# A change to a kernel

A Trainium2 kernel in raw Bass. Each change is traced through the code before it is run; then its result is given, and at the end why.

## The inputs

From the reference program:

~~~python
kernel_name = 'mk_cond_seq_d4_seqx_r4_fd4b12'
~~~

The reference program's inputs, by name, type and shape:

~~~text
x: float32 [8, 512, 256]
cond_256: float32 [8, 64]
L0_cond_attn_gamma_w: float32 [256, 64]
L0_cond_attn_beta_w: float32 [256, 64]
L0_cond_W_q: float32 [256, 256]
L0_cond_W_k: float32 [256, 256]
L0_cond_W_v: float32 [256, 256]
L0_cond_W_o: float32 [256, 256]
L0_cond_attn_alpha_w: float32 [256, 64]
L0_cond_ffn_gamma_w: float32 [256, 64]
L0_cond_ffn_beta_w: float32 [256, 64]
L0_cond_gate_w: float32 [1024, 256]
L0_cond_hidden_w: float32 [1024, 256]
L0_cond_out_w: float32 [256, 1024]
L0_cond_out_b: float32 [256]
L0_cond_ffn_alpha_w: float32 [256, 64]
L1_cond_norm_w: float32 [256, 64]
L1_cond_up_w: float32 [2048, 256]
L1_cond_down_w: float32 [256, 1024]
L2_cond_Wd: float32 [128, 256]
L2_cond_bd: float32 [128]
L2_cond_Wu: float32 [256, 128]
L2_cond_bu: float32 [256]
L2_cond_Wdd: float32 [32768, 64]
L2_cond_bdd: float32 [32768]
L2_cond_Wdu: float32 [32768, 64]
L2_cond_bdu: float32 [32768]
L3_cond_weight: float32 [256]
L3_cond_bias: float32 [256]
L3_cond_lin_w: float32 [256, 64]
L3_cond_lin_b: float32 [256]
~~~

## The kernel

This version passes the check below. Parts that the changes do not touch are left out, as marked.

~~~python
from contextlib import ExitStack
import numpy as np
import concourse.bass as bass
from concourse import mybir
F32 = mybir.dt.float32
F32R = mybir.dt.float32r
BF16 = mybir.dt.bfloat16
ALU = mybir.AluOpType
ACT = mybir.ActivationFunctionType
AX = mybir.AxisListType
P = 128
B, T, D = 8, 512, 256
HEADS, HD = 16, 16
NC = 64
FF = 1024
BN = 128
TT = T // P
KC = D // P
FC = FF // P
G = 4
# ... lines 21 to 27 stand in the diff
ROUND = 1.5 * 2.0 ** 23
HYPER = 2 * BN * D // 2
SLICE = HYPER // B
HN = 256
AG, AB, FG, FB, L1S = range(5)
NV = 5
# ... lines 34 to 36 left out
class Mark:
    def __init__(self, counter, section, at):
        self.counter, self.section, self.at = counter, section, at
class Counter:
    def __init__(self, prog, sem, step):
        self.prog, self.sem, self.step, self.n, self.pre = prog, sem, step, 0, 0
    def mark(self):
        self.n += self.step
        return Mark(self, self.prog.section, self.n)
class Slot:
    def __init__(self, prog, name):
        self.name, self.free = name, []
# ... lines 49 to 51 left out
        self.trips, self.items, self.start, self.total, self.left = trips, {}, {}, {}, {}
class Engine:
    def __init__(self, prog, name, sem):
        self.prog, self.name = prog, name
        self.counter = Counter(prog, sem, 1)
        self.carrier = prog.carrier if name in ("pool", "sp") else None
    def __call__(self, fn, after=(), mark=None, carried=False):
# ... lines 59 to 65 left out
    def mark(self):
        if self.last[2] is None:
            self.last[2] = self.counter
            return self.counter.mark()
        return Mark(self.last[2], self.prog.section, self.last[2].n)
    def wait(self, *marks):
        self.prog.section.items.setdefault(self.name, []).append([None, list(marks), None, True])
    def play(self, e):
        for c in [self.counter] + [c for c in self.prog.counters if c.step != 1 and self.name == "sp"]:
            if c.pre:
                e.sem_inc(c.sem, c.pre)
        for section in self.prog.sections:
            items = section.items.get(self.name, [])
            if section.trips:
                for c, n in section.start.items():
                    if n:
                        e.wait_ge(c.sem, c.pre + n)
# ... lines 83 to 87 left out
    def play_items(self, e, items, section, i):
        seen = {}
        for fn, marks, raised, carried in items:
# ... lines 91 to 103 left out
            for c, at in need.items():
# ... lines 105 to 107 left out
                e.wait_ge(c.sem, i * section.total[c] + (c.pre + at) if section.trips else c.pre + at)
                if section.trips and (self.carrier is not None or carried):
                    e.sem_inc(self.prog.carrier, 1)
            if fn is not None:
                ins = fn(e, i)
                if raised is not None:
                    ins.then_inc(raised.sem, raised.step)
class Program:
    def __init__(self, nc, ctx):
        self.nc, self.ctx = nc, ctx
        self.slots, self.counters = [], []
        self.carrier = ctx.enter_context(nc.semaphore("carrier"))
        self.sections = [Section(0)]
        self.section = self.sections[0]
    def sem(self, name):
        return self.ctx.enter_context(self.nc.semaphore(name))
    def engine(self, name):
        e = Engine(self, name, self.sem(f"done_{name}"))
        self.counters.append(e.counter)
        return e
    def dma_counter(self, name):
        c = Counter(self, self.sem(f"dma_{name}"), 16)
        self.counters.append(c)
        return c
# ... lines 132 to 137 left out
        self.section = s
        for slot in self.slots:
# ... lines 140 to 146 left out
        for slot in self.slots:
            s.left[slot.name] = [m for m in slot.free if isinstance(m, Mark)]
        self.sections.append(Section(0))
        self.section = self.sections[-1]
        for slot in self.slots:
            slot.free = s.left[slot.name]
def weave(*flows):
    live = [[f[0], f[1], f[2] if len(f) > 2 else 10 ** 6] for f in flows]
    while live:
        for f in list(live):
            for _ in range(f[1]):
                if next(f[0], END) is END:
                    f[2] = 0
                    break
            f[2] -= 1
            if f[2] <= 0:
                live.remove(f)
def take(flow, n):
    for _ in range(n):
        next(flow, None)
def run(flow):
    for _ in flow:
        pass
def cond_seq(nc, x, cond_t, vec_t, row_t, wqk_t, wv_t, wo_t, wg_t, wh_t, wout_t, out_b, wup_t, wdown_t,
             hyper, wd_t, bdd_t, wu_t, bdu_t, bd, bu, lin_b, ln_w, ln_b, out):
    with ExitStack() as ctx:
        prog = Program(nc, ctx)
# ... lines 174 to 176 left out
        qk_dram = dram("qk_parts", (2, 3, D, T), BF16)
        rows_dram = dram("rows", (B, NR * D), F32)
        hyper_dram = dram("hyper_out", (2 * B, HYPER), F32)
        mid_dram = dram("mid", (B, P, TT, D), F32)
        def sb(name, shape, dt=F32, on=ctx):
            return on.enter_context(nc.sbuf_tensor(name, shape, dt))
        psum = ctx.enter_context(nc.psum_tensor("psum", [P, 8, 512], F32))
        bank = [prog.slot(f"bank{k}") for k in range(8)]
        def mm(out_, lhs, rhs, start, stop, after=(), **kw):
            pe(lambda e, i: e.matmul(out_, lhs, rhs, start=start, stop=stop, **kw), after)
        def transpose(out_, in_, ident_, after=()):
            pe(lambda e, i: e.transpose(out_, in_, ident_), after)
        def activation(out_, in_, func, after=(), **kw):
            act(lambda e, i: e.activation(out_, in_, func, **kw), after)
            return act.mark()
        def copy(eng, out_, in_, after=()):
            if eng is act:
                return activation(out_, in_, ACT.Copy, after)
            eng(lambda e, i: e.tensor_copy(out_, in_), after)
            return eng.mark()
        def tt(eng, out_, a, b, op, after=()):
            eng(lambda e, i: e.tensor_tensor(out_, a, b, op), after)
            return eng.mark()
        def ts(eng, out_, a, s1, s2, op0, op1, after=()):
            eng(lambda e, i: e.tensor_scalar(out_, a, s1, s2, op0, op1), after)
            return eng.mark()
        def dma(counter, dst, src, after=()):
            def start(e, i):
                return e.dma_start(dst(i) if callable(dst) else dst, src(i) if callable(src) else src)
            return sp(start, after, mark=counter)
        def f32(ap):
            return ap.bitcast(F32)
        def fp32_terms(high, low, w_high, w_low):
            return ((high, w_high), (high, w_low), (low, w_high))
        ident = sb("ident", [P, P])
        ident16 = sb("ident16", [P, P], BF16)
        ones = sb("ones", [P, P])
        mhalf = sb("mhalf", [P, TT])
        zero = sb("zero", [P, 1])
        rounds = sb("rounds", [P, 2])
        vecs = sb("vecs", [P, NV * KC, B])
        vec = sb("vec", [P, NV * KC])
        hyper_lhs = sb("hyper_lhs", [P, 32])
        down_mean = sb("down_mean", [P, 1])
        bc = sb("bc", [P, 3, D])
# ... lines 222 to 236 left out
        QS = sb("QS", [P, HEADS, T], BF16, big)
        KS = sb("KS", [P, HEADS, T], BF16, big)
        Hh = sb("Hh", [P, KC, T], F32R, big)
        Hl = sb("Hl", [P, KC, T], F32R, big)
        H = sb("H", [P, KC * T], F32, big)
        XN = H[:, :].rearrange("p (t d) -> p t d", t=TT)
        XA = sb("XA", [P, TT, D], F32, big)
        X1 = sb("X1", [P, TT, D], F32, big)
        VA = sb("VA", [P, TT, HEADS, 2 * HD], F32, big)
        MR = sb("MR", [3 * G, T], BF16, big)
        NM = sb("NM", [P, NG, TT, G], F32, big)
        NMs = sb("NMs", [P, TT, 3, G], F32, big)
        NMr = sb("NMr", [P, TT, G], F32, big)
        NM16 = sb("NM16", [P, TT, G], BF16, big)
        ss = sb("ss", [P, TT], F32, big)
        rms = sb("rms", [P, 2, TT], F32, big)
        rec = sb("rec", [P, TT, G], F32, big)
# ... lines 254 to 256 left out
        def split_pair(name, chunks, n):
            high = sb(name + "_high", [P, chunks, n], F32R, big)
            with ExitStack() as s:
                whole = sb(name + "_whole", [P, chunks, n], F32, s)
            return high, sb(name + "_low", [P, chunks, n], F32R, big), whole
        WQKh, WQKl, WQK = split_pair("WQK", KC, 2 * D)
        WVh, WVl, WV = split_pair("WV", KC, D)
        WOh, WOl, WO = split_pair("WO", KC, D)
        WGh, WGl, WG = split_pair("WG", KC, FF)
        WHh, WHl, WH = split_pair("WH", KC, FF)
        WOUTh, WOUTl, WOUT = split_pair("WOUT", FC, D)
        WUPh, WUPl, WUP = split_pair("WUP", KC, 2 * FF)
        WDN = sb("WDN", [P, FC, D], BF16, big)
        base = nc.sbuf_base
        with ExitStack() as s:
# ... lines 272 to 280 stand in the diff
            Q16 = sb("Q16", [P, 2, FF], BF16, s)
            QT16 = sb("QT16", [P, 2, FC, P], BF16, s)
        sb("hold_first", [P, 2 * G * T], F32, big)
        with ExitStack() as s:
            OA = sb("OA", [P, 2, T], F32, s)
            ON = sb("ON", [P, TT, D], F32, s)
            OTh = sb("OTh", [P, KC, T], F32R, s)
            OTl = sb("OTl", [P, KC, T], F32R, s)
        with ExitStack() as s:
            TAB = sb("TAB", [P, (NV + 3) * D], F32, s)
            DW = sb("DW", [P, FC * D], F32, s)
        with ExitStack() as s:
            SG = sb("SG", [P, 2, T], F32, s)
            PP = sb("PP", [P, 2, T], F32, s)
            PPh = sb("PPh", [P, 2, T], F32R, s)
# ... lines 296 to 310 stand in the diff
        dma(c_in, TAB[0:NC, 0:NV * D], vec_t)
        tables_in = dma(c_in, TAB[0:NC, NV * D:(NV + 3) * D], row_t)
        slot["XA_ready"] = dma(c_x, XA[:, :, :], x[0].rearrange("(t p) d -> p t d", p=P))
        def load_weights(name, whole, src, queue=sp):
            src = src.rearrange("(c p) n -> p c n", p=P)
            return queue(lambda e, i: e.dma_start(whole, src), mark=c_w[name])
        arrived = {"qk": load_weights("qk", WQK[:, :, :], wqk_t), "v": load_weights("v", WV[:, :, :], wv_t)}
        for n, v in enumerate((lin_b, ln_w, ln_b, out_b)):
            rowv_in = dma(c_rowv, ROWV[0:B, n * D:(n + 1) * D], v.partition_broadcast(B))
        def split_weights(name, high, low, whole, there):
            h2, l2, w2 = (w[:, :, :].rearrange("p c n -> p (c n)") for w in (high, low, whole))
            m_high = copy(act, h2, w2, [there])
            return tt(dve, l2, w2, f32(h2), ALU.subtract, [m_high])
        for t in range(TT):
            pool(lambda e, i, t=t: e.memset(VA[:, t, :, HD:2 * HD], 1.0))
        va_init = pool.mark()
        dve(lambda e, i: e.memset(KS[STACK:STACK + 3, :, :], 1.0))
        ones_there = dve.mark()
        copy(dve, hyper_lhs[0:NC, 0:B], cond2[0:NC, :], [tables_in, const])
        hyper_ready = copy(dve, hyper_lhs[NC:P, B:2 * B], cond2[NC:P, :])
        for v in range(NV * KC):
# ... lines 332 to 335 left out
            mm(psum[0:B, 6 + k, 0:n], cond2[0:NC, :], TAB[0:NC, NV * D + 512 * k:NV * D + 512 * k + n], True, True)
        m_tab = pe.mark()
        m_v = copy(dve, vecs[:, :, :].rearrange("p v b -> p (v b)"), psum[:, 0, 0:NV * KC * B], [m_vec])
        m_v = ts(dve, vecs[:, L1S * KC:(L1S + 1) * KC, :], vecs[:, L1S * KC:(L1S + 1) * KC, :], 1.0, None,
                 ALU.add, ALU.bypass, [m_v])
        slot["vec"].free = [m_v]
# ... lines 342 to 348 stand in the diff
                    free = slot["H"].free if t == 0 else []
                    dve(lambda e, i, t=t: e.tensor_tensor_reduce(
                        out=XN[:, t, :], in0=src[:, t, :], in1=src[:, t, :], scale=1.0, scalar=0.0,
                        op0=ALU.mult, op1=ALU.add, accum_out=ss[:, t:t + 1]), src_ready[t] + free + slot["ss"].free)
# ... lines 353 to 391 stand in the diff
            return dve.mark()
        def next_batch(i):
            return 0 if i is None else (i + 1) % B
        def load_next():
            slot["XA_ready"] = dma(c_x, XA[:, :, :], lambda i: x[bass.ds(next_batch(i), 1)].rearrange("o (t p) d -> p (o t) d", p=P)
                        if i is not None else x[0].rearrange("(t p) d -> p t d", p=P), slot["XA"].free)
        def norm_next(banks):
            mv = load_vec(next_batch, slot["vec"].free)
            readers = []
            act.wait(mv)
# ... lines 402 to 439 stand in the diff
                    t = 2 * th + t2
                    k = 0
# ... lines 442 to 455 stand in the diff
        ring_at = [0]
        def ring():
            k = RING[ring_at[0] % len(RING)]
            ring_at[0] += 1
            return k
        def maxima(h, th, k):
# ... lines 462 to 469 stand in the diff
            r = dve.mark()
            bank[k].free = bank[k + 1].free = [r]
            slot["nm"] = r
        def maxima_parts(g):
            m = slot["nm"]
            left = NM[:, g, :, :]
            for part in range(3):
                m = copy(dve, NM16[:, :, :], left, [m] + slot["NMs"].free)
                m = copy(dve, NMs[:, :, part, :], NM16[:, :, :], [m])
                if part < 2:
                    m = tt(dve, NMr[:, :, :], left, NM16[:, :, :], ALU.subtract, [m])
                    left = NMr[:, :, :]
            return m
        def maxima_rows(g, k, m):
            for t in range(TT):
                transpose(psum[0:3 * G, k, t * P:(t + 1) * P], NMs[:, t, :, :].rearrange("p q j -> p (q j)"), ident[:, :],
                          [m] + bank[k].free)
            m = pe.mark()
            slot["NMs"].free = [m]
            m = activation(MR[:, :], psum[0:3 * G, k, :], ACT.Copy, [m] + slot["MR"].free)
            bank[k].free = [m]
            for part in range(3):
                r = STACK + part
# ... lines 493 to 511 stand in the diff
                       ready + (bank[7].free if kc == 0 else []) + ["V_ready"], tile_position=(0, 32 * j))
                m = pe.mark()
                slot[f"PR{pr}"].free = [m]
# ... lines 515 to 526 stand in the diff
                m = pe.mark()
                slot[f"OA{b}"].free = [m]
                o = psum[:, k, :].rearrange("p (t j d) -> p t j d", t=TT, j=G)
                dve(lambda e, i: e.reciprocal(rec[:, :, :], o[:, :, :, HD]), [m])
                m = dve.mark()
                dst = ON[:, :, g * G * HD:(g + 1) * G * HD].rearrange("p t (j d) -> p t j d", j=G)
                r4 = rec[:, :, :].unsqueeze(3).broadcast_to([P, TT, G, HD])
                m = tt(dve, dst, o[:, :, :, 0:HD], r4, ALU.mult, [m] + (slot["ON"].free if g == 0 else []))
                bank[k].free = [m]
                return m
# ... lines 537 to 543 stand in the diff
                return m
            pend, evac, parts = None, None, None
            for step in range(HEADS):
                g, kc = divmod(step, G)
                pr = kc % 2
                lead = step + LEAD
                scores(G * g, kc, pr, 0)
# ... lines 551 to 560 stand in the diff
                        evac = (pend[0], group_out(pend[0], m))
                done = scores(G * g + 3, kc, pr, 3)
                if parts is not None:
                    maxima_rows(*parts[0:1], ring(), parts[1])
                    parts = None
                if lead < HEADS:
                    maxima(lead, 1, 2)
                    if lead % G == G - 1:
                        parts = (lead // G, maxima_parts(lead // G))
                pend = (g, kc, pr, [done])
                yield
# ... lines 572 to 580 stand in the diff
                for t in range(TT):
                    transpose(psum[:, tb[c], t * P:(t + 1) * P], ON[:, t, c * P:(c + 1) * P], ident[:, :],
                              slot["ON_ready"] + bank[tb[c]].free)
                m = pe.mark()
                mh = activation(OTh[:, c, :], psum[:, tb[c], :], ACT.Copy, [m] + slot["OT"].free)
                ml = tt(dve, OTl[:, c, :], psum[:, tb[c], :], f32(OTh[:, c, :]), ALU.subtract, [mh])
                bank[tb[c]].free = [ml]
            slot["ON"].free = [m]
            yield
            for th in range(2):
                bk = ob[th]
                for t2 in range(2):
                    t = 2 * th + t2
                    k = 0
                    for kc in range(KC):
                        for h, w in fp32_terms(OTh, OTl, WOh, WOl):
                            mm(psum[:, bk, t2 * D:(t2 + 1) * D], h[:, kc, t * P:(t + 1) * P], w[:, kc, :], k == 0, k == 5,
                               [ml] + (bank[bk].free if t2 == 0 else []) if k == 0 else ())
                            k += 1
                m = pe.mark()
                yield
                al = bc[:, R_ALPHA_A:R_ALPHA_A + 1, :].broadcast_to([P, 2, D])
                dst = ON[:, 2 * th:2 * th + 2, :]
                m2 = tt(dve, dst, psum[:, bk, :].rearrange("p (t d) -> p t d", t=2), al, ALU.mult,
                        [m] + slot["ON"].free + slot["bc_ready"])
                bank[bk].free = [m2]
                x1 = X1[:, 2 * th:2 * th + 2, :]
                m2 = tt(dve, x1, x1, dst, ALU.add, [m2] + slot["X1_ready"])
                slot["X1_tile"][2 * th] = slot["X1_tile"][2 * th + 1] = [m2]
            slot["OT"].free = [m]
            slot["ON"].free = [m2]
            yield
        def swiglu():
            ready = slot["H_tile"][TT - 1]
            pend = None
            def out_products(f, b, ready_):
                for t in range(TT):
                    bk = 4 + t // 2
                    k = 0
                    for h, w in fp32_terms(PPh, PPl, WOUTh, WOUTl):
                        mm(psum[:, bk, (t % 2) * D:(t % 2 + 1) * D], h[:, b, t * P:(t + 1) * P], w[:, f, :],
                           f == 0 and k == 0 and t % 2 == 0, f == FC - 1 and k == 2, ready_ + (bank[bk].free if f == 0 else []),
# ... lines 623 to 626 left out
                return m
            for f in range(FC):
                b = f % 2
                gb, hb = 2 * b, 2 * b + 1
                cols = slice(f * P, (f + 1) * P)
                marks = []
# ... lines 633 to 639 stand in the diff
                    marks.append(pe.mark())
                m = activation(SG[:, b, :], psum[:, gb, :], ACT.Silu, [marks[0]] + slot[f"SG{b}"].free)
                bank[gb].free = [m]
                m = tt(dve, PP[:, b, :], SG[:, b, :], psum[:, hb, :], ALU.mult, [m, marks[1]] + slot[f"PP{b}"].free)
                bank[hb].free = [m]
                slot[f"SG{b}"].free = [m]
                mh = activation(PPh[:, b, :], PP[:, b, :], ACT.Copy, [m] + slot[f"PX{b}"].free)
                ml = tt(dve, PPl[:, b, :], PP[:, b, :], f32(PPh[:, b, :]), ALU.subtract, [mh])
                slot[f"PP{b}"].free = [ml]
                if pend is not None:
# ... lines 650 to 656 stand in the diff
                dst = PP[:, th, :].rearrange("p (t d) -> p t d", t=2)
                m2 = tt(dve, dst, psum[:, 4 + th, :].rearrange("p (t d) -> p t d", t=2), al, ALU.mult,
                        [m] + slot[f"PP{th}"].free)
                bank[4 + th].free = [m2]
                x1 = X1[:, 2 * th:2 * th + 2, :]
                m2 = tt(dve, x1, x1, dst, ALU.add, [m2] + slot["X1_ready"])
                slot[f"PP{th}"].free = [m2]
                slot["X1_tile"][2 * th] = slot["X1_tile"][2 * th + 1] = [m2]
                yield
            slot["bc"].free = [m2]
            yield
        def geglu():
            pend = None
            def down(t, b, ready_):
# ... lines 671 to 676 left out
                m = copy(act, QT16[:, b, :, :].rearrange("p f t -> p (f t)"), tb, [m] + slot[f"QT16{b}"].free)
                bank[4].free = [m]
                return m
            def finish(t, b, ready_):
                for f in range(FC):
                    mm(psum[:, 5, 0:D], QT16[:, b, f, :], WDN[:, f, :], f == 0, f == FC - 1, ready_ + bank[5].free)
                m = pe.mark()
                slot[f"QT16{b}"].free = [m]
                dve(lambda e, i: e.scalar_tensor_tensor(out=X1[:, t, :], in0=psum[:, 5, 0:D], scalar=quant[:, b, 2:3],
                                                        in1=X1[:, t, :], op0=ALU.mult, op1=ALU.add), [m])
                m = dve.mark()
                bank[5].free = [m]
                slot[f"quant{b}"].free = [m]
# ... lines 690 to 695 stand in the diff
                    gb, vb = 2 * (pair % 2), 2 * (pair % 2) + 1
                    pair += 1
                    marks = []
                    ready = slot["H_tile"][t]
                    for bk, off in ((gb, FF), (vb, 0)):
                        cols = slice(off + hf * 512, off + hf * 512 + 512)
                        k = 0
                        for kc in range(KC):
                            for h, w in fp32_terms(Hh, Hl, WUPh, WUPl):
                                mm(psum[:, bk, :], h[:, kc, t * P:(t + 1) * P], w[:, kc, cols], k == 0, k == 5,
                                   ready + bank[bk].free if k == 0 else ())
                                k += 1
                        marks.append(pe.mark())
# ... lines 709 to 726 left out
                m = activation(hv, hv, ACT.Identity, [m], scale=quant[:, b, 3:4], bias=rounds[:, 0:1])
                m = activation(Q16[:, b, :], hv, ACT.Identity, [m] + slot[f"Q16{b}"].free, scale=1.0, bias=rounds[:, 1:2])
                slot[f"HV{b}"].free = [m]
                last = (t, b, [m])
            slot["Hparts"].free = [marks[1]]
            finish(*older)
            yield
            m = down(*last)
            yield
            m = finish(last[0], last[1], [m])
            there = dma(c_mid, lambda i: mid_dram[bass.ds(i, 1)].rearrange("o p t d -> (o p) t d"), X1[:, :, :], [m])
            slot["X1"].free = [there]
            yield
# ... lines 740 to 750 stand in the diff
                m = pe.mark()
                slot["HW"].free = [m]
                if q + 1 < quarters:
                    hyper_load(q + 1)
                m = copy(act, HO[:, :], psum[:, bk, 0:HN], [m] + slot["HO"].free)
                bank[bk].free = [m]
                for j in range(G):
                    dma(c_ho, lambda i, q=q, j=j: hyper_dram[:, bass.ds(i * SLICE + (q * G + j) * HN, HN)],
                        HO[32 * j:32 * j + 2 * B, :], [m])
                slot["HO"].free = [Mark(c_ho, prog.section, c_ho.n)]
                yield
        slot["H_tile"] = [[] for _ in range(TT)]
        slot["X1_tile"] = [[] for _ in range(TT)]
        slot["mrow"] = {}
        run(norm_next((0, 1)))
        for name, whole, src in (("o", WO[:, :, :], wo_t), ("gate", WG[:, :, :], wg_t), ("hidden", WH[:, :, :], wh_t),
                                 ("out", WOUT[:, :, :], wout_t), ("up", WUP[:, :, :], wup_t),
                                 ("down", DW[:, :].rearrange("p (c n) -> p c n", c=FC), wdown_t)):
# ... lines 769 to 775 stand in the diff
        tt(dve, rows[:, 2 * D:3 * D], psum[0:B, 6, D:2 * D], rowv[:, 3 * D:4 * D], ALU.mult)
        m_rows = tt(dve, rows[:, 3 * D:4 * D], psum[0:B, 7, 0:D], rowv[:, 0:D], ALU.add)
        bank[6].free = bank[7].free = [m_rows]
        m = activation(rows[:, 3 * D:4 * D], rows[:, 3 * D:4 * D], ACT.Tanh, [m_rows])
        m = tt(dve, rows[:, 3 * D:4 * D], rows[:, 3 * D:4 * D], rowv[:, 2 * D:3 * D], ALU.add, [m])
        m = tt(dve, rows[:, 3 * D:4 * D], rows[:, 3 * D:4 * D], rowv[:, D:2 * D], ALU.mult, [m])
        m = tt(dve, rows[:, 3 * D:4 * D], rows[:, 3 * D:4 * D], rowv[:, 2 * D:3 * D], ALU.add, [m])
        rows_there = dma(c_in, rows_dram, rows, [m])
        slot["X1"].free = [rows_there]
        sp.wait(rows_there)
# ... lines 786 to 789 left out
        weights_ready = split_weights("up", WUPh, WUPl, WUP, arrived["up"])
        dve(lambda e, i: e.tensor_reduce(quant[:, 0, 0:1], DW[:, :], AX.X, ALU.add, apply_absolute_value=True),
# ... lines 792 to 795 left out
        m = ts(dve, down_mean[:, :], psum[:, 3, 0:1], 1.0 / (D * FF), 1e-5, ALU.mult, ALU.max, [m])
        dve(lambda e, i: e.reciprocal(quant[:, 0, 1:2], down_mean[:, :]), [m])
        m = dve.mark()
        m = ts(dve, DW[:, :], DW[:, :], quant[:, 0, 1:2], ROUND, ALU.mult, ALU.add, [m])
        m = ts(dve, DW[:, :], DW[:, :], ROUND, 1.0, ALU.subtract, ALU.min, [m])
# ... lines 801 to 807 stand in the diff
        load_next()
        slot["bc_ready"] = [dma(c_bc, bc[:, :, :], lambda i: rows_dram[bass.ds(i, 1), 0:3 * D]
                                .rearrange("o (r d) -> o r d", r=3).broadcast_to([P, 3, D]), slot["bc"].free)]
# ... lines 811 to 844 stand in the diff
        raw = [sb(f"raw{k}", [P, 2, D]) for k in range(2)]
        wb = [sb(f"wb{k}", [P, 2, D]) for k in range(2)]
        wbh = [sb(f"wbh{k}", [P, 2, D], F32R) for k in range(2)]
        wbl = [sb(f"wbl{k}", [P, 2, D], F32R) for k in range(2)]
        dn = [sb(f"dn{k}", [P, T]) for k in range(2)]
        dnh = [sb(f"dnh{k}", [P, T], F32R) for k in range(2)]
        dnl = [sb(f"dnl{k}", [P, T], F32R) for k in range(2)]
# ... lines 852 to 867 left out
        for e in (pe, act, dve, pool, sp):
            e.wait(*everything)
# ... lines 870 to 881 left out
        def l2l3(k):
# ... lines 883 to 889 left out
            for kc in range(KC):
                dma(n, raw[k][:, 0, kc * BN:(kc + 1) * BN],
                    lambda i, kc=kc: hyper_dram[bass.ds(at(i) + kc * B, 1), 0:HYPER // 2]
                    .rearrange("o (p n) -> (o p) n", p=P))
                dma(n, raw[k][64 * kc:64 * kc + 64, 1, :],
                    lambda i, kc=kc: hyper_dram[bass.ds(at(i) + kc * B, 1), HYPER // 2:HYPER]
# ... lines 896 to 903 left out
            mh = activation(wbh[k][:, :, :], wb[k][:, :, :], ACT.Copy, [m] + s2[f"wbp{k}"].free)
            w_ready = tt(dve, wbl[k][:, :, :], wb[k][:, :, :], f32(wbh[k][:, :, :]), ALU.subtract, [mh])
            s2[f"wb{k}"].free = [w_ready]
            for c in range(KC):
# ... lines 908 to 912 left out
                mh = activation(xth[k][:, c, :], psum[:, bk, :], ACT.Copy, [m] + s2[f"xt{k}"].free)
# ... lines 914 to 931 left out
            mh = activation(dnh[k][:, :], dn[k][:, :], ACT.Copy, [m] + s2[f"dnp{k}"].free)
            ml = tt(dve, dnl[k][:, :], dn[k][:, :], f32(dnh[k][:, :]), ALU.subtract, [mh])
# ... lines 934 to 973 left out
        sp.wait(*[Mark(c, prog.sections[0], c.n) for c in c_y])
# ... lines 975 to 1028 left out
~~~

## The check

Each version is built for the chip and then run in the instruction-level simulator with its race detector on. The run must end, and the outputs must be finite and agree with the reference within bounds. A version can fail by a data race, a semaphore race, a deadlock, NaN or inf, wrong values, a read of memory that it has not written, or a refusal by the build. The simulator fills memory that was never written with NaN and refuses most reads of bytes that still belong to an earlier tile.

## Change 1, to the kernel above

~~~diff
--- before.py
+++ after.py
@@ -21,7 +21,7 @@
 NG = HEADS // G
 STACKED = ((0, 0, 1, 1, 0, 2), (0, 1, 0, 1, 2, 0))
 STACK = len(STACKED[0]) * HD
-LEAD = 6
+LEAD = 8
 SOFTMAX_SCALE = 0.25
 RMS_EPS, LN_EPS = 1e-6, 1e-5
 DELTA_SCALE = 0.1
@@ -272,9 +272,11 @@
             PR = sb("PR", [P, 2, G, T], F32, s)
         with ExitStack() as s:
             QT = sb("QT", [P, 2, 3, T], BF16, s)
-            QR = sb("QR", [P, 2, T], F32, s)
+            QR = sb("QR", [P, T], F32, s)
+            Gh = sb("Gh", [P, KC, T], F32R, s)
+            Gl = sb("Gl", [P, KC, T], F32R, s)
         with ExitStack() as s:
-            sb("hold_queries", [P, 5 * T], F32, s)
+            sb("hold_queries", [P, 4 * T], F32, s)
             ROWV = sb("ROWV", [P, 4 * D], F32, s)
         with ExitStack() as s:
             HV = sb("HV", [P, 2, FF], F32, s)
@@ -296,15 +298,15 @@
             PPl = sb("PPl", [P, 2, T], F32R, s)
         sb("hold_second", [P, 8 * T], F32, big)
         slot = {n: prog.slot(n) for n in
-                ("QS", "KS", "H", "Hparts", "XA", "X1", "VA", "MR", "NMs", "ss", "rms", "rec", "vec", "bc",
+                ("QS", "KS", "H", "Hparts", "Gparts", "QR", "XA", "X1", "VA", "MR", "NMs", "ss", "rms", "rec", "vec", "bc",
                  "HW", "HO", "QT0", "QT1", "PR0", "PR1", "HV0", "HV1", "Q160", "Q161", "QT160", "QT161",
                  "OA0", "OA1", "ON", "OT", "SG0", "SG1", "PP0", "PP1", "PX0", "PX1", "quant0", "quant1",
-                 "qk_dram", "mid_dram")}
+                 "qk_dram0", "qk_dram1")}
         c_in, c_rowv, c_x, c_res, c_bc, c_hw, c_ho, c_m, c_mid, c_out = (
             prog.dma_counter(n) for n in ("in", "row_vectors", "x", "residual", "rows", "hyper", "hyper_out", "maxima", "mid", "out"))
         c_w = {n: prog.dma_counter("w_" + n) for n in ("qk", "v", "o", "gate", "hidden", "out", "up", "down")}
         c_qk = [prog.dma_counter(f"qk_out{k}") for k in range(2)]
-        c_stack = prog.dma_counter("stacks")
+        c_stack = [prog.dma_counter(f"stacks{k}") for k in range(2)]
         cond2 = HO[:, 0:B]
         dma(c_in, cond2[0:NC, :], cond_t)
         dma(c_in, cond2[NC:P, :], cond_t)
@@ -342,7 +344,8 @@
         slot["VA"].free = [va_init]
         bank[0].free = [m_v]
         slot["HO"].free = [m_tab, hyper_ready]
-        def norm(src, src_ready, src_reader, gamma, beta, banks):
+        def norm(src, src_ready, src_reader, gamma, beta, banks, to="H"):
+            high, low = {"H": (Hh, Hl), "G": (Gh, Gl)}[to]
             inv = {}
             for th in range(TT // 2):
                 for t in (2 * th, 2 * th + 1):
@@ -353,39 +356,41 @@
                 two = slice(2 * th, 2 * th + 2)
                 m = ts(pool, rms[:, 0, two], ss[:, two], 1.0 / D, RMS_EPS, ALU.mult, ALU.add,
                        [dve.mark()] + slot["rms"].free)
-                inv[2 * th] = inv[2 * th + 1] = tt(pool, rms[:, 1, two], rms[:, 0, two], mhalf[:, two], ALU.pow, [m])
-                ss_read = m
+                inv[th] = tt(pool, rms[:, 1, two], rms[:, 0, two], mhalf[:, two], ALU.pow, [m])
+            slot["ss"].free = [m]
+            yield
+            up = {}
+            for th in range(TT // 2):
+                for t in (2 * th, 2 * th + 1):
+                    m = ts(dve, XN[:, t, :], src[:, t, :], rms[:, 1, t:t + 1], None, ALU.mult, ALU.bypass, [inv[th]])
+                bk = banks[th]
+                for c in range(KC):
+                    for t2 in range(2):
+                        transpose(psum[:, bk, c * D + t2 * P:c * D + t2 * P + P], XN[:, 2 * th + t2, c * P:(c + 1) * P],
+                                  ident[:, :], [m] + bank[bk].free)
+                up[th] = pe.mark()
                 yield
-            slot["ss"].free = [ss_read]
-            pend = None
-            def low(t, whole):
-                m = tt(dve, Hl[:, :, t * P:(t + 1) * P], XN[:, t, :].rearrange("p (c t) -> p c t", c=KC),
-                       f32(Hh[:, :, t * P:(t + 1) * P]), ALU.subtract, [whole] + slot["Hparts"].free)
-                slot["H_tile"][t] = [m]
-                return m
-            for t in range(TT):
-                m = ts(dve, XN[:, t, :], src[:, t, :], rms[:, 1, t:t + 1], None, ALU.mult, ALU.bypass, [inv[t]])
-                slot["rms"].free = [m]
-                src_reader += [m]
-                bk = banks[t % 2]
+            slot["rms"].free = [m]
+            src_reader += [m]
+            for th in range(TT // 2):
+                bk = banks[th]
+                tokens = slice(2 * th * P, (2 * th + 2) * P)
+                whole = XN[:, 2 * th:2 * th + 2, :]
                 for c in range(KC):
-                    transpose(psum[:, bk, c * P:(c + 1) * P], XN[:, t, c * P:(c + 1) * P], ident[:, :],
-                              [m] + bank[bk].free)
-                up = pe.mark()
-                for dst, free in ((Hh[:, :, t * P:(t + 1) * P], slot["Hparts"].free),
-                                  (XN[:, t, :].rearrange("p (c t) -> p c t", c=KC), [])):
-                    for c in range(KC):
-                        b = vec[:, beta * KC + c:beta * KC + c + 1] if beta is not None else zero[:, :]
-                        md = activation(dst[:, c, :], psum[:, bk, c * P:(c + 1) * P], ACT.Identity, [up] + free,
-                                        scale=vec[:, gamma * KC + c:gamma * KC + c + 1], bias=b)
-                bank[bk].free = [md]
-                if pend is not None:
-                    low(*pend)
-                pend = (t, md)
+                    g = vec[:, gamma * KC + c:gamma * KC + c + 1]
+                    b = vec[:, beta * KC + c:beta * KC + c + 1] if beta is not None else None
+                    seen = psum[:, bk, c * D:(c + 1) * D]
+                    mh = activation(high[:, c, tokens], seen, ACT.Identity, [up[th]] + slot[to + "parts"].free,
+                                    scale=g, bias=zero[:, :] if b is None else b)
+                    ts(dve, whole[:, c, :], seen, g, b, ALU.mult, ALU.bypass if b is None else ALU.add, [up[th]])
+                mw = dve.mark()
+                bank[bk].free = [mh, mw]
+                ml = tt(dve, low[:, :, tokens], whole, f32(high[:, :, tokens]), ALU.subtract,
+                        [mh, mw] + slot[to + "parts"].free)
+                slot["H_tile"][2 * th] = slot["H_tile"][2 * th + 1] = [ml]
                 yield
-            slot["vec_read"] = md
-            slot["H"].free = [low(*pend)]
-            yield
+            slot["vec_read"] = [mh, mw]
+            slot["H"].free = [ml]
         def load_vec(index, after):
             dve(lambda e, i: e.tensor_copy(vec[:, :], vecs[:, :, bass.ds(index(i), 1)].rearrange("p v o -> p (v o)")),
                 after)
@@ -402,38 +407,41 @@
             for _ in norm(XA, [[slot["XA_ready"]]] * TT, readers, AG, AB, banks):
                 yield
             slot["XA"].free = readers[-1:]
-            slot["vec"].free = [slot["vec_read"]]
-        def qkv_next(banks):
-            ready = slot["H_tile"][TT - 1]
-            for n, m4 in enumerate((0, 2, 1, 3)):
+            slot["H_next"] = slot["H_tile"][TT - 1]
+            slot["vec"].free = slot["vec_read"]
+        def qk_next(half, banks):
+            for n, wq in enumerate((0, 1)):
+                m4 = wq * KC + half
                 bk = banks[n % 2]
                 cols = slice(m4 * P, (m4 + 1) * P)
                 k = 0
                 for kc in range(KC):
                     for w, h in ((WQKh, Hh), (WQKh, Hl), (WQKl, Hh)):
                         mm(psum[:, bk, :], w[:, kc, cols], h[:, kc, :], k == 0, k == 5,
-                           ready + bank[bk].free if k == 0 else ())
+                           slot["H_next"] + bank[bk].free if k == 0 else ())
                         k += 1
                 m = pe.mark()
+                slot["Hparts"].free = [m]
                 yield
-                b = n % 2
-                qt = slot[f"QT{b}"]
-                m = activation(QT[:, b, 0, :], psum[:, bk, :], ACT.Copy, [m] + qt.free)
-                m = tt(dve, QR[:, b, :], psum[:, bk, :], QT[:, b, 0, :], ALU.subtract, [m])
+                qt = slot[f"QT{n}"]
+                m = activation(QT[:, n, 0, :], psum[:, bk, :], ACT.Copy, [m] + qt.free)
+                m = tt(dve, QR[:, :], psum[:, bk, :], QT[:, n, 0, :], ALU.subtract, [m] + slot["QR"].free)
                 bank[bk].free = [m]
-                m = activation(QT[:, b, 1, :], QR[:, b, :], ACT.Copy, [m])
-                ml = tt(dve, QT[:, b, 2, :], QR[:, b, :], QT[:, b, 1, :], ALU.subtract, [m])
-                wq, c = divmod(m4, KC)
-                w = dma(c_qk[b], qk_dram[wq, :, c * P:(c + 1) * P, :].rearrange("h p t -> p h t"), QT[:, b, :, :],
-                        [ml] + slot["qk_dram"].free)
+                m = activation(QT[:, n, 1, :], QR[:, :], ACT.Copy, [m])
+                ml = tt(dve, QT[:, n, 2, :], QR[:, :], QT[:, n, 1, :], ALU.subtract, [m])
+                slot["QR"].free = [ml]
+                w = dma(c_qk[n], qk_dram[wq, :, half * P:(half + 1) * P, :].rearrange("h p t -> p h t"), QT[:, n, :, :],
+                        [ml] + slot[f"qk_dram{half}"].free)
                 qt.free = [w]
                 S, name = ((QS, "QS"), (KS, "KS"))[wq]
                 for row, part in enumerate(STACKED[wq]):
-                    src = qk_dram[wq, part, c * P:(c + 1) * P, :].rearrange("(h r) t -> r h t", r=HD)
-                    dma(c_stack, S[row * HD:(row + 1) * HD, 8 * c:8 * c + 8, :], src, [w] + slot[name].free)
-                loaded = Mark(c_stack, prog.section, c_stack.n)
-            slot["qk_dram"].free = [loaded]
-            slot["stacks_ready"] = [loaded]
+                    src = qk_dram[wq, part, half * P:(half + 1) * P, :].rearrange("(h r) t -> r h t", r=HD)
+                    loaded = dma(c_stack[half], S[row * HD:(row + 1) * HD, 8 * half:8 * half + 8, :], src,
+                                 [w] + slot[name].free)
+            slot[f"qk_dram{half}"].free = [loaded]
+            slot[f"stacks{half}"] = [loaded]
+            yield
+        def v_next(banks):
             for th in range(TT // 2):
                 bk = banks[th % 2]
                 for t2 in range(2):
@@ -442,14 +450,14 @@
                     for kc in range(KC):
                         for h, w in fp32_terms(Hh, Hl, WVh, WVl):
                             mm(psum[:, bk, t2 * D:(t2 + 1) * D], h[:, kc, t * P:(t + 1) * P], w[:, kc, :], k == 0, k == 5,
-                               bank[bk].free if k == 0 and t2 == 0 else ())
+                               slot["H_next"] + bank[bk].free if k == 0 and t2 == 0 else ())
                             k += 1
                 m = pe.mark()
-                yield
+                slot["Hparts"].free = [m]
                 m2 = copy(act, VA[:, 2 * th:2 * th + 2, :, 0:HD],
                           psum[:, bk, :].rearrange("p (t h d) -> p t h d", t=2, h=HEADS), [m] + slot["VA"].free)
                 bank[bk].free = [m2]
-            slot["Hparts"].free = [m]
+                yield
             slot["V_ready"] = [m2]
         started = [False]
         RING = (4, 5, 6)
@@ -462,8 +470,7 @@
             for t2 in range(2):
                 t = 2 * th + t2
                 mm(psum[:, k + t2, :], QS[0:STACK, h, t * P:(t + 1) * P], KS[0:STACK, h, :], True, True,
-                   ["stacks_ready"] * started[0] + slot["stacks_ready"] * (not started[0])
-                   + bank[k].free + bank[k + 1].free)
+                   ([f"stacks{h // 8}"] if started[0] else slot[f"stacks{h // 8}"]) + bank[k].free + bank[k + 1].free)
             m = pe.mark()
             out_ = NM[:, h // G, 2 * th:2 * th + 2, h % G]
             dve(lambda e, i: e.tensor_reduce(out_, psum[:, k:k + 2, :], AX.X, ALU.max, negate=True), [m])
@@ -493,19 +500,20 @@
                 dma(c_m, QS[r:r + 1, G * g:G * g + G, :], MR[G * part:G * part + G, :], [m])
             slot["mrow"][g] = [Mark(c_m, prog.section, c_m.n)]
             slot["MR"].free = slot["mrow"][g]
-        def maxima_lead(banks):
+        def maxima_lead(k):
             started[0] = False
             for h in range(LEAD):
                 for th in range(2):
-                    maxima(h, th, banks[0])
+                    maxima(h, th, k)
                     yield
                 if h % G == G - 1:
                     m = maxima_parts(h // G)
-                if h % G == 0 and h:
-                    maxima_rows(h // G - 1, banks[1], m)
+                    yield
+                    maxima_rows(h // G, k, m)
+                    yield
         def attention():
             started[0] = True
-            slot["mrow"] = {0: ["mrow0"]}
+            slot["mrow"] = {g: [f"mrow{g}"] for g in range(LEAD // G)}
             def products(g, kc, pr, ready):
                 for j in range(G):
                     mm(psum[32 * j:32 * j + 32, 7, :], VA[:, kc, G * g + j, :], PR[:, pr, j, :], kc == 0, kc == TT - 1,
@@ -515,12 +523,11 @@
                 return m
             def group_out(g, m):
                 b = g % 2
-                m = copy(dve, OA[:, b, :], psum[:, 7, :], [m] + slot[f"OA{b}"].free)
+                m = copy(act, OA[:, b, :], psum[:, 7, :], [m] + slot[f"OA{b}"].free)
                 bank[7].free = [m]
                 return m
-            def group_norm(g, m):
+            def group_norm(g, m, k):
                 b = g % 2
-                k = ring()
                 for t in range(TT):
                     transpose(psum[:, k, t * P:(t + 1) * P], OA[:, b, t * P:(t + 1) * P], ident[:, :],
                               [m] + bank[k].free)
@@ -537,7 +544,7 @@
             def scores(h, kc, pr, j):
                 k = ring()
                 mm(psum[:, k, :], KS[0:STACK + 3, h, kc * P:(kc + 1) * P], QS[0:STACK + 3, h, :], True, True,
-                   ["stacks_ready"] + slot["mrow"][h // G] + bank[k].free)
+                   [f"stacks{h // 8}"] + slot["mrow"][h // G] + bank[k].free)
                 m = pe.mark()
                 m = activation(PR[:, pr, j, :], psum[:, k, :], ACT.Exp, [m] + slot[f"PR{pr}"].free, scale=SOFTMAX_SCALE)
                 bank[k].free = [m]
@@ -551,10 +558,10 @@
                 scores(G * g + 1, kc, pr, 1)
                 if lead < HEADS:
                     maxima(lead, 0, 0)
+                scores(G * g + 2, kc, pr, 2)
                 if evac is not None:
-                    group_norm(*evac)
+                    group_norm(*evac, 2)
                     evac = None
-                scores(G * g + 2, kc, pr, 2)
                 if pend is not None:
                     m = products(*pend)
                     if pend[1] == TT - 1:
@@ -572,9 +579,8 @@
             m = products(*pend)
             slot["VA"].free = slot["KS"].free = slot["QS"].free = [m]
             mo = group_out(pend[0], m)
-            slot["PR_done"] = m
-            yield
-            slot["ON_ready"] = [group_norm(pend[0], mo)]
+            yield
+            slot["ON_ready"] = [group_norm(pend[0], mo, 6)]
             yield
         def attn_out(tb, ob):
             for c in range(KC):
@@ -633,7 +639,7 @@
                 for w2, bk in (((WGh, WGl), gb), ((WHh, WHl), hb)):
                     k = 0
                     for kc in range(KC):
-                        for w, h in ((w2[0], Hh), (w2[0], Hl), (w2[1], Hh)):
+                        for w, h in ((w2[0], Gh), (w2[0], Gl), (w2[1], Gh)):
                             mm(psum[:, bk, :], w[:, kc, cols], h[:, kc, :], k == 0, k == 5,
                                ready + bank[bk].free if k == 0 else ())
                             k += 1
@@ -650,7 +656,7 @@
                     out_products(*pend)
                 pend = (f, b, [ml])
                 yield
-            slot["Hparts"].free = [marks[1]]
+            slot["Gparts"].free = [marks[1]]
             m = out_products(*pend)
             for th in range(2):
                 al = bc[:, R_ALPHA_F:R_ALPHA_F + 1, :].broadcast_to([P, 2, D])
@@ -690,6 +696,7 @@
                 return m
             pair = 0
             last = older = None
+            act.wait(*[m for k in range(2) for m in slot[f"QT{k}"].free])
             for t in range(TT):
                 b = t % 2
                 for hf in range(2):
@@ -740,11 +747,9 @@
         def hyper_load(q):
             slot["HW_ready"] = [dma(c_hw, HW[:, :], lambda i: hyper[:, bass.ds(i * SLICE + q * G * HN, G * HN)],
                                     slot["HW"].free)]
-        def hyper_slice():
+        def hyper_slice(bk):
             quarters = SLICE // (G * HN)
             for q in range(quarters):
-                yield
-                bk = 6
                 for j in range(G):
                     mm(psum[32 * j:32 * j + 32, bk, 0:HN], hyper_lhs[:, :], HW[:, j * HN:(j + 1) * HN], True, True,
                        slot["HW_ready"] + bank[bk].free, tile_position=(0, 32 * j))
@@ -769,7 +774,9 @@
             arrived[name] = load_weights(name, whole, src, pool)
         pe.wait(split_weights("qk", WQKh, WQKl, WQK, arrived["qk"]))
         pe.wait(split_weights("v", WVh, WVl, WV, arrived["v"]))
-        run(qkv_next((2, 3)))
+        run(qk_next(0, (2, 3)))
+        run(qk_next(1, (2, 3)))
+        run(v_next((4, 5)))
         rowv = ROWV[0:B, :]
         rows = X1[0:B, :, :].rearrange("p t d -> p (t d)")
         copy(dve, rows[:, 0:2 * D], psum[0:B, 6, 0:2 * D], [m_tab, rowv_in])
@@ -801,7 +808,7 @@
         signs_ready = ts(dve, WDN[:, :, :].rearrange("p c n -> p (c n)"), DW[:, :], -1.0, None, ALU.max, ALU.bypass, [m])
         pe.wait(ones_there, va_init, weights_ready, signs_ready)
         act.wait(m_rows)
-        run(maxima_lead((6, 4)))
+        run(maxima_lead(6))
         prog.loop(B)
         slot["X1_ready"] = [dma(c_res, X1[:, :, :], lambda i: x[bass.ds(i, 1)].rearrange("o (t p) d -> p (o t) d", p=P),
                                 slot["X1"].free)]
@@ -811,34 +818,55 @@
         hyper_load(0)
         attn = attention()
         take(attn, 10)
-        weave((attn, 1, 6), (norm_next((0, 1)), 2))
-        nxt, fin = qkv_next((2, 3)), attn_out((0, 1), (4, 5))
+        weave((attn, 1, 6), (norm_next((0, 1)), 1))
+        qk0, qk1, nv, fin, hyp = qk_next(0, (2, 3)), qk_next(1, (2, 3)), v_next((2, 3)), attn_out((0, 1), (4, 5)), hyper_slice(6)
         take(attn, 1)
-        take(nxt, 2)
+        take(qk0, 1)
         take(attn, 1)
-        slot["QT_over"] = None
-        take(nxt, 1)
+        take(qk0, 1)
         take(fin, 1)
-        weave((nxt, 2), (fin, 1))
+        take(qk0, 1)
+        take(nv, 1)
+        take(fin, 2)
+        take(nv, 1)
+        take(fin, 1)
         mv = load_vec(lambda i: i, slot["vec"].free)
         act.wait(mv)
-        run(norm(X1, slot["X1_tile"], [], FG, FB, (0, 1)))
+        norm2 = norm(X1, slot["X1_tile"], [], FG, FB, (0, 1), "G")
+        take(norm2, 1)
+        take(qk1, 1)
+        take(hyp, 1)
+        take(norm2, 2)
+        take(qk1, 1)
+        take(norm2, 1)
+        take(hyp, 1)
+        take(norm2, 1)
+        take(qk1, 1)
         m = tt(pool, X1[:, :, :], X1[:, :, :], bc[:, R_ALPHA_F_B:R_ALPHA_F_B + 1, :].broadcast_to([P, TT, D]), ALU.add,
                slot["rms"].free)
         slot["X1_ready"] = [m]
-        weave((swiglu(), 1), (hyper_slice(), 1))
-        lead = maxima_lead((6, 4))
+        ffn, lead = swiglu(), maxima_lead(6)
+        take(ffn, 1)
+        weave((ffn, 1, FC - 1), (lead, 3))
+        run(lead)
+        run(ffn)
         l1 = geglu()
         norm3 = norm(X1, slot["X1_tile"], [], L1S, None, (0, 1))
+        take(norm3, 1)
+        take(hyp, 1)
         take(norm3, 3)
-        weave((l1, 1), (norm3, 2), (lead, 1))
-        slot["vec"].free = [slot["vec_read"]]
-        prog.section.left["stacks_ready"] = slot["stacks_ready"]
-        prog.section.left["V_ready"] = slot["V_ready"]
-        prog.section.left["mrow0"] = slot["mrow"][0]
+        take(l1, 1)
+        take(norm3, 1)
+        take(l1, 1)
+        run(hyp)
+        run(l1)
+        slot["vec"].free = slot["vec_read"]
+        for name in ("stacks0", "stacks1", "V_ready"):
+            prog.section.left[name] = slot[name]
+        for g in range(LEAD // G):
+            prog.section.left[f"mrow{g}"] = slot["mrow"][g]
         prog.end_loop()
         big.close()
-        print_marks = {c.sem: c.n for c in prog.counters}
         x3 = [sb(f"x3_{k}", [P, TT, D]) for k in range(2)]
         xth = [sb(f"xth{k}", [P, KC, T], F32R) for k in range(2)]
         xtl = [sb(f"xtl{k}", [P, KC, T], F32R) for k in range(2)]
~~~

### Trace

1. The hunks in order.
 - `LEAD` goes from 6 to 8.
 - `QR` shrinks to [P, T]. `Gh` and `Gl` are new after it. `hold_queries` goes from 5T to 4T.
 - New slots are Gparts, QR and qk_dram0/1. `c_stack` becomes two semaphores.
 - `norm` gets target H or G, and evacuates banks[th] with act and dve after all transposes. It yields at other places.
 - `norm_next` keeps `H_next`. `qkv_next` splits into `qk_next(half)` and `v_next`.
 - `maxima` waits on stacks0/1. `maxima_lead(k)` uses one bank pair, with rows for groups 0 and 1. Attention takes mrow0 and mrow1 as carried names.
 - `group_out` moves to act. `group_norm` gets bank 2, or 6 at the end.
 - swiglu reads Gh/Gl and frees Gparts. geglu begins with an act wait on the QT frees.
 - `hyper_slice(bk)` uses bank 6. The loop schedule is rewritten with explicit `take` counts, and the carried names follow.

2. Space in the first overlay. PR is 2*4*512*4 = 16384 bytes. QT is 6144, QR 2048, Gh 4096 and Gl 4096, also 16384. HV 8192 + Q16 4096 + QT16 4096 gives 16384. hold_first is 2*4*512*4 = 16384. ROWV starts at 4*512*4 = 8192, just past QR, and reaches 12288 inside the Gh area, which the prologue does not use. The space closes.

3. Does QT (over PR0) overwrite probabilities still being read? The final `products(*pend)` is traced in the 17th attention take, before `take(qk0, 1)` issues its matmuls. The QT write waits on the PE mark after those matmuls, so PE has passed the products. Gh/Gl lie over PR1. Their act write waits `up[th]`, later still, and the dve write of Gl waits `mh`. Before HV, `act.wait(*[m ... slot[f"QT{k}"].free])` covers the QT DMAs. The first writer of HV is in lines left out.

4. LEAD = 8. `maxima_lead` closes groups 0 and 1 at h = 3 and 7. In attention, lead = 8 at step 0 and 15 at step 7. Group 2 rows are issued at step 4 and needed at step 8; group 3 rows are issued at 8 and needed at 12. `c_m` is shared, but `MR.free = mrow[g]` makes each group's DMAs follow the arrival of the previous group's. mrow0 cannot be met by group 1 increments.

5. Semaphores of `c_stack`. Each half issues 12 loads (6 for Q, 6 for K), and only the last mark is used, so no partial count is waited on. `c_qk[n]` of half 1 follows `qt.free = [w]` of half 0. This closes.

6. Generator counts. `attn_out` has four yields and is taken 1+2+1 = 4 times. `qk_next` has three, and each half gets three. `v_next` yields at the end of each th, with `slot["V_ready"] = [m2]` behind the second yield. Two takes never reach that assignment, so the carried V_ready is the prologue's mark. Does products read VA too early? It also waits on `done`, an act mark of this trip's exp, which is later on the same counter than the VA copy. The stale mark is dominated; how the name is resolved is left out.

7. `norm` yields once after ss, twice in the transpose loop and twice in the evacuation loop: five. norm2 is taken 1+2+1+1 = 5 times. The lines after the fifth yield, `vec_read` and `H.free`, do not run. XN is reused by dve after `X1_tile` marks, which are later dve counts. vec is reloaded at step 10 of the next trip, after dve has waited on PE work that followed norm3. Neither omission exposes an access.

8. New norm operands. `whole[:, c, :]` is [P, 256] and `seen` is psum columns c*256 to c*256+255. Transposes land at c*D + t2*P, so the 256 token columns agree. The dve overwrite of XN waits `up[th]`, after PE has read both tiles. Values and shapes close.

9. What orders the two evacuations? The activation reads `psum[:, bk, c*D:(c+1)*D]` after `up[th]`, and the dve `ts` reads the same slice also after only `up[th]`. ScalarE and VectorE may thus read one bank on the same partitions together. The Trainium skill, PSUM page, says that any two of the three engines on one bank and quadrant at once raise PSUM_COLLISION, two reads included. Nothing orders this pair. Whether the simulator reports read against read is not settled by the printed lines.

10. Banks of norm2 beside its neighbours: norm2 uses 0 and 1, `qk1` uses 2 and 3, `hyp` uses 6. They are disjoint. swiglu uses 0 to 3 and 4, 5, while `lead` uses 6 and 7; norm2 is fully evacuated after its fifth take. This closes.

11. Banks of norm3 beside geglu. The order is `take(norm3, 1)`, `take(hyp, 1)`, `take(norm3, 3)`, `take(l1, 1)`, `take(norm3, 1)`. After four takes: yield 1 is ss, yield 2 the transposes of th=0 into bank 0, yield 3 the transposes of th=1 into bank 1, yield 4 the evacuation of bank 0. Bank 1 holds tokens 256 to 511, unread, and `bank[1].free` still names the marks from before norm3, since `bank[bk].free = [mh, mw]` for th=1 has not run.

12. The first take of `l1` starts with pair = 0: `gb, vb = 2 * (pair % 2), 2 * (pair % 2) + 1` gives 0 and 1, with no yield before the matmuls. The vb matmuls write `psum[:, 1, :]` with start at k == 0, and wait only H_tile[0] (the bank 0 `ml`) plus the stale `bank[1].free`. So PE overwrites the transposes with the first up-projection half.

13. Is the later read ordered with that write? In the fifth take, act reads bank 1 with `[up[th]] + slot["Hparts"].free`. Both marks precede the pair-0 matmuls on PE. The printed lines give act no wait on `marks[1]`; the elementwise lines 709-726 are left out. If act waits there only for the gb bank, its read of bank 1 is unordered with the vb matmul. If it waits for both banks, the read is ordered after the overwrite and Hh/Hl for tiles 2 and 3 are wrong.

14. Ranking. The bank 1 overwrite is certain by issue order and damages every batch. It shows as an unordered PE write against the act read, or else as wrong values. The unordered act/dve pair of step 9 points to the same class and is already reached in the prologue. The forecast is a data race or bank conflict, with wrong values as the alternative.

Verdict before the run: it fails with a data race (chance of passing: 7 in 100).

### Result

The version failed with a data race.

~~~text
PsumBankConflict: PSUM bank conflict (core 0): Activation READ(psum) and the earlier DVE READ(psum) both use PSUM bank 0, partitions 0-31, and nothing orders them: the earlier instruction is DVE instruction #20 and engine Activation is only synchronized with DVE instructions through #16.
Prior Instruction I-1600 : DVE TensorScalarPtr out=[dt.float32@H_set+256:[[1024, 128], [1, 256]]] in=[dt.float32@psum_set+256:[[4096, 128], [1, 256]], dt.float32@vec_set+1:[[10, 128], [1, 1]], dt.float32@vec_set+3:[[10, 128], [1, 1]]] op0=AluOpType.mult reverse0=False op1=AluOpType.add reverse1=False apply_transpose=False is_tensor_scalar_addr=False is_scalar_tensor_tensor=False is_tensor_tensor_scan=False negate_second_output=False  update:S[done_dve]++1
Current Instruction I-826 : ACT Activation wait:S[done_pe]>=191 out=[dt.float32r@Hh_set:[[1024, 128], [1, 256]]] in=[dt.float32@psum_set:[[4096, 128], [1, 256]], dt.float32@vec_set+2:[[10, 128], [1, 1]], dt.float32@vec_set:[[10, 128], [1, 1]], 0] func=ActivationFunctionType.Identity  update:S[done_act]++1
~~~

## Trying a fix

Step 9 found it: I-826 is the activation for c = 0 on bank 0, I-1600 (DVE #20) the `ts` for c = 1. VectorE must wait for both activations. Steps 11-13's bank 1 overwrite is mended with banks 6 and 7, step 6's stale V_ready with another take.

~~~diff
--- before.py
+++ after.py
@@ -383,5 +383,9 @@
                     mh = activation(high[:, c, tokens], seen, ACT.Identity, [up[th]] + slot[to + "parts"].free,
                                     scale=g, bias=zero[:, :] if b is None else b)
-                    ts(dve, whole[:, c, :], seen, g, b, ALU.mult, ALU.bypass if b is None else ALU.add, [up[th]])
+                for c in range(KC):
+                    g = vec[:, gamma * KC + c:gamma * KC + c + 1]
+                    b = vec[:, beta * KC + c:beta * KC + c + 1] if beta is not None else None
+                    seen = psum[:, bk, c * D:(c + 1) * D]
+                    ts(dve, whole[:, c, :], seen, g, b, ALU.mult, ALU.bypass if b is None else ALU.add, [up[th], mh])
                 mw = dve.mark()
                 bank[bk].free = [mh, mw]
@@ -829,5 +833,5 @@
         take(nv, 1)
         take(fin, 2)
-        take(nv, 1)
+        take(nv, 2)
         take(fin, 1)
         mv = load_vec(lambda i: i, slot["vec"].free)
@@ -852,5 +856,5 @@
         run(ffn)
         l1 = geglu()
-        norm3 = norm(X1, slot["X1_tile"], [], L1S, None, (0, 1))
+        norm3 = norm(X1, slot["X1_tile"], [], L1S, None, (6, 7))
         take(norm3, 1)
         take(hyp, 1)
~~~

Both activations now precede both VectorE reads in every `norm`, and the next PE write still waits for both engines. Banks 6 and 7 are free of `lead` by then, and `hyp` evacuates bank 6 before the transposes. No space changes, and the extra take issues no instruction. The risk is a further fault in the rewritten schedule that the early stop hid, especially around carried marks or left-out lines. Chance of passing: 72 in 100.

The patched version passed the check.

The run confirms that the patched version passes in the simulator; it was not run on a chip. The patch cures the conflict and gives up the overlap of ScalarE and VectorE within one bank; across `banks[th]` they may still overlap. "VectorE must wait for both activations" is too strong: the reverse order would also do. Neither `(6, 7)` nor `take(nv, 2)` was run alone, so the run does not show that either was needed.

## Why change 1 failed

The rule is on the Trainium skill's PSUM page: two engines on one bank and quadrant must be ordered, even for reads and for disjoint columns. Before the change only ScalarE read these banks in `norm`, and `low` subtracted in SBUF, so no reads by two engines needed ordering there.

A chip can be hit too, where the two reads overlap in time: the page measures PSUM_COLLISION for this pairing of reads, disjoint columns included, and mostly wrong data.

The trace in hindsight. The forecast of a data race was right. Step 9 decided it, and its open doubt, whether read against read is reported, is settled: it is. Step 14 put the bank 1 overwrite first, although the reported pair is met first, in the prologue as that step itself says. Its "damages every batch" goes past step 13, which leaves open whether the read comes after the overwrite or is merely unordered with it. The overwrite of steps 11 and 12 holds on the printed lines, but no run showed it. The patched version moves `norm3` to banks 6 and 7, which geglu's printed matmuls do not write. Steps 3, 6 and 13 leaned partly on left-out lines.

To carry over. When two of TensorE, ScalarE and VectorE touch PSUM, check every pair of their accesses, reads against reads included, by bank and quadrant, not by column, for marks that order them; a shared wait on the PE mark orders neither against the other.
